# A change to a kernel

A Trainium2 kernel in raw Bass. Each change is traced through the code before it is run; then its result is given, and at the end why.

## The inputs

From the reference program:

~~~python
kernel_name = 'mk_recurrent_d1_jaxref_r4_dee1c3'
_drawn_inputs = setup_inputs
def setup_inputs(seed: int=0):
    np.random.seed(seed)
    _w = jnp.asarray
    def _L0_attn_setup():
        import jax, jax.numpy as jnp
        import numpy as np
        B, S, H = (4, 512, 512)
        key = jax.random.key(seed)
        k1, k2, k3 = jax.random.split(key, 3)
        xav_qkv = float(np.sqrt(6.0 / (H + 3 * H)))
        xav_out = float(np.sqrt(6.0 / (H + H)))
        return {'hidden_states': jax.random.normal(k1, (B, S, H), dtype=jnp.float32), 'w_qkv': jax.random.uniform(k2, (3 * H, H), minval=-xav_qkv, maxval=xav_qkv, dtype=jnp.float32), 'b_qkv': jnp.zeros((3 * H,), dtype=jnp.float32), 'w_out': jax.random.uniform(k3, (H, H), minval=-xav_out, maxval=xav_out, dtype=jnp.float32), 'b_out': jnp.zeros((H,), dtype=jnp.float32)}
    _L0_attn_in = _L0_attn_setup()
    def _L0_ffn_setup():
        import jax, jax.numpy as jnp
        import numpy as np
        TOP_K = 2
        EPS = 1e-06
        key = jax.random.key(seed)
        ks = jax.random.split(key, 5)
        B, S, D, E = (4, 512, 512, 8)
        sd = 1.0 / np.sqrt(D)
        return {'x': jax.random.normal(ks[0], (B, S, D), jnp.float32), 'router_w': jax.random.normal(ks[1], (D, E), jnp.float32) * sd, 'router_b': jnp.zeros((E,), jnp.float32), 'expert_w': jax.random.normal(ks[2], (E, D, D), jnp.float32) * sd, 'expert_b': jnp.zeros((E, D), jnp.float32), 'proj_w': jax.random.normal(ks[3], (D, D), jnp.float32) * sd, 'proj_b': jnp.zeros((D,), jnp.float32), 'norm_w': jnp.ones((D,), jnp.float32)}
    _L0_ffn_in = _L0_ffn_setup()
    _d = {'L0_attn_hidden_states': _L0_attn_in['hidden_states'], 'L0_attn_w_qkv': _L0_attn_in['w_qkv'], 'L0_attn_b_qkv': _L0_attn_in['b_qkv'], 'L0_attn_w_out': _L0_attn_in['w_out'], 'L0_attn_b_out': _L0_attn_in['b_out'], 'L0_ffn_router_w': _L0_ffn_in['router_w'], 'L0_ffn_router_b': _L0_ffn_in['router_b'], 'L0_ffn_expert_w': _L0_ffn_in['expert_w'], 'L0_ffn_expert_b': _L0_ffn_in['expert_b'], 'L0_ffn_proj_w': _L0_ffn_in['proj_w'], 'L0_ffn_proj_b': _L0_ffn_in['proj_b'], 'L0_ffn_norm_w': _L0_ffn_in['norm_w']}
    _x0 = _d['L0_attn_hidden_states']
    _d['L0_attn_hidden_states'] = jax.random.normal(jax.random.fold_in(jax.random.key(seed), 1), (2, 1024, 512), dtype=_x0.dtype)
    del _x0
    return _d
def setup_inputs(seed=0):
    import zlib
    import numpy as np
    out = dict(_drawn_inputs(seed))
    spreads = {'L0_attn_b_qkv': (0.0, 0.1),
     'L0_attn_b_out': (0.0, 0.1),
     'L0_ffn_router_b': (0.0, 0.446),
     'L0_ffn_expert_b': (0.0, 0.8),
     'L0_ffn_proj_b': (0.0, 0.387),
     'L0_ffn_norm_w': (1.0, 0.2)}
    factors = {}
    for name, (base, spread) in spreads.items():
        noise = np.random.default_rng([zlib.crc32(name.encode()), seed]).standard_normal(out[name].shape)
        drawn = base * np.exp(spread * noise) if base else spread * noise
        out[name] = jnp.asarray(drawn.astype(out[name].dtype))
    for name, factor in factors.items():
        out[name] = (out[name] * factor).astype(out[name].dtype)
    return out
~~~

## The kernel

This version passes the check below. Parts that the changes do not touch are left out, as marked.

~~~python
from contextlib import ExitStack
import concourse.bass as bass
from concourse import mybir
P = 128
F32 = mybir.dt.float32
F32R = mybir.dt.float32r
I32 = mybir.dt.int32
ALU = mybir.AluOpType
ACT = mybir.ActivationFunctionType
AX = mybir.AxisListType
ds = bass.ds
LN_EPS = 1e-5
# ... lines 13 to 16 left out
        self.eng, self.sem, self.base, self.k, self.total = eng, sem, 0, 0, 0
# ... lines 18 to 21 left out
    def enter(self, turn, steps):
        self.total = self.base + self.k
        self.base, self.k, self.steps = self.total + turn * steps, 0, steps
    def leave(self, turns):
        assert self.k == self.steps, (self.k, self.steps)
        self.base, self.k = self.total + turns * self.steps, 0
def gated_attention_moe(nc, x, w_qkv, b_qkv, w_out_t, b_out, router_w, router_b,
                        expert_w, expert_b, proj_w, proj_b, norm_w, out):
    B, S, D = x.shape
    E = router_w.shape[1]
    T = B * S
    KC = D // P
    G = T // P
    GB = S // P
    QB = 4
    NB = GB // QB
    NP = E + 2
    SLOT_TILES = 2 * T // P + E
    EARLY = 3
    SCALE = float(D) ** -0.5
    assert D == KC * P == 512 and GB % QB == 0 and SLOT_TILES % 2 == 0
    x_v = x.rearrange("b (t p) h -> b p t h", p=P)
    x_g = x.rearrange("b (t p) h -> (b t) p h", p=P)
    out_g = out.rearrange("b (t p) h -> (b t) p h", p=P)
    wqkv_v = w_qkv.rearrange("(w c p) h -> w p c h", w=3, p=P)
# ... lines 47 to 49 left out
    xn_d = nc.dram_tensor("xn_scratch", (T, D), F32).ap()
    s_d = nc.dram_tensor("s_scratch", (T, D), F32).ap()
    y_d = nc.dram_tensor("y_scratch", (SLOT_TILES * P, D), F32).ap()
    tab_d = nc.dram_tensor("slot_token", (SLOT_TILES * P, 1), I32).ap()
# ... lines 54 to 60 stand in the diff
        def sem(name):
            return ctx.enter_context(nc.semaphore(name))
        def sems(name, n):
            return [sem(f"{name}{i}") for i in range(n)]
# ... lines 65 to 70 left out
        ids = sb("ids", [P, G], I32)
# ... lines 72 to 74 left out
        stats = sb("stats", [P, GB, 6])
        mean = sb("mean", [P, G])
        rstd = sb("rstd", [P, G])
        shift = sb("shift", [P, G])
# ... lines 79 to 83 left out
        sbias = sb("sbias", [P, D])
        w1 = sb("w1", [P, G])
# ... lines 86 to 91 stand in the diff
        idv = sb("idv", [P, 1], I32)
        st_h = sb("st_h", [P, 2, KC, P], F32R)
        st_l = sb("st_l", [P, 2, KC, P], F32R)
        xb = sb("xb", [P, GB, D])
        wraw = xb[:, :, :].rearrange("p (a c) n -> p a c n", a=2)
        xn = sb("xn", [P, 2, D])
        with ExitStack() as a:
            wkeep = sb("wkeep", [P, EARLY - 1, 2, KC, D], F32R, a)
            nw_h = sb("nw_h", [P, KC, D], F32R, a)
            nw_l = sb("nw_l", [P, KC, D], F32R, a)
            xt_h = sb("xt_h", [P, KC, S], F32R, a)
            xt_l = sb("xt_l", [P, KC, S], F32R, a)
            v_h = sb("v_h", [P, GB, D], F32R, a)
            v_l = sb("v_l", [P, GB, D], F32R, a)
            mw_h = sb("mw_h", [P, KC, D], F32R, a)
            mw_l = sb("mw_l", [P, KC, D], F32R, a)
# ... lines 108 to 111 left out
            prob = sb("prob", [P, S], F32, a)
            so = sb("so", [P, 2, D], F32, a)
# ... lines 114 to 119 stand in the diff
            pw_l = sb("pw_l", [P, KC, D], F32R, a)
# ... lines 121 to 131 stand in the diff
            z = sb("z", [P, R, D], F32, a)
# ... lines 133 to 138 stand in the diff
        with ExitStack() as a:
            route = sb("route", [P, 10, G, E], F32, a)
# ... lines 141 to 143 left out
        sc = ctx.enter_context(nc.psum_tensor("sc", [P, 2, 2, 512], F32))
        tp = ctx.enter_context(nc.psum_tensor("tp", [P, 2, KC, P], F32))
# ... lines 146 to 152 stand in the diff
        fold_h = sem("fold_h")
        fold_l = sem("fold_l")
        pre = sem("pre")
        vecs = sem("vecs")
        pre_done = sem("pre_done")
        dv = sem("dv")
        xn_ready = sem("xn_ready")
        xn_st = sems("xn_st", 2)
# ... lines 161 to 167 stand in the diff
        ab_hi = sem("ab_hi")
        ab_read = sem("ab_read")
# ... lines 170 to 172 left out
        ptr_done = sem("ptr_done")
        pt_hi = sem("pt_hi")
        pt_lo = sem("pt_lo")
        so_st = sems("so_st", 2)
# ... lines 177 to 182 left out
        scat = sem("scat")
        we_in = sems("we_in", 2)
        wr_in = sems("wr_in", 2)
        w_split = sem("w_split")
# ... lines 187 to 202 stand in the diff
        c_lo = sem("c_lo")
        xp_in = sem("xp_in")
# ... lines 205 to 208 left out
        m_done = sem("m_done")
        o_done = sem("o_done")
        o_st = sems("o_st", 4)
# ... lines 212 to 214 left out
        PEEL = E
        @block.sync
        def _(sp):
            sp.sem_inc(so_st[0], 16)
# ... lines 219 to 235 stand in the diff
                        sp.dma_start(s_g[ds(GB * b + QB * i + j, 1), :, :].rearrange("a p n -> p (a n)"),
                                     so[:, j % 2, :]).then_inc(so_st[j % 2], 16)
            def load_late(n):
                e = EARLY + n
                if n < 2:
                    sp.wait_ge(w_split, 2 * (e - 1))
                else:
# ... lines 243 to 277 stand in the diff
            sp.dma_start(nrm_bc[:, :], norm_w.rearrange("(a n) -> a n", a=1).to_broadcast([P, D]))\
# ... lines 279 to 301 stand in the diff
                sp.wait_ge(xn_st[q], 8 * G)
                sp.wait_ge(y_st[q], 8 * SLOT_TILES)
        @block.gpsimd
        def _(pool):
# ... lines 306 to 319 left out
            pool.iota(ids[:, :], [[P, G]], base=0, channel_multiplier=1).then_inc(const, 1)
            link(pool.memset(zeros[:, :], 0))
            pool.dma_start(tab_d.rearrange("(p i) a -> p (i a)", p=P), zeros[:, :]).then_inc(zero_out, 16)
# ... lines 323 to 325 left out
            link(pool.memset(rb_bc[:, :], 0.0))
# ... lines 327 to 351 stand in the diff
                pool.wait_ge(we_in[e % 2], 16 * (e // 2 + 1))
                pool.tensor_copy(W[:, e, 0, :, :], wraw[:, e % 2, :, :]).then_inc(w_split, 1)
                pool.wait_ge(w_split, 2 * e + 1)
                pool.tensor_tensor(W[:, e, 1, :, :], wraw[:, e % 2, :, :], W[:, e, 0, :, :], ALU.subtract)\
                    .then_inc(w_split, 1)
# ... lines 357 to 440 stand in the diff
                with act.Fori(0, NB) as i:
# ... lines 442 to 445 left out
                    def pt_split(j):
                        act.wait_ge(ptr_done, 1 + g0 + QB * i + j + 1)
# ... lines 448 to 458 left out
            def g_split(i, h):
                act.wait_ge(g_t, i + 1)
                nc.scalar.copy(st_h[:, h, :, :], tp[:, h, :, :]).then_inc(g_hi, 1)
            def silu(i, h):
                act.wait_ge(ab_read, 2 + 24 * B + i + 1)
                nc.scalar.activation(yt[:, h, :], yt[:, h, :], ACT.Silu).then_inc(silu_d, 1)
            def w_high(n):
                e = EARLY + n
                act.wait_ge(wr_in[e % 2], 16 * (n // 2 + 1))
# ... lines 468 to 474 stand in the diff
                    w_high(i)
# ... lines 476 to 484 left out
            def c_split(g, h):
                act.wait_ge(c_t, g + 1)
                nc.scalar.copy(st_h[:, h, :, :], tp[:, h, :, :]).then_inc(c_hi, 1)
            def squares(g, q):
                act.wait_ge(ab_read, 2 + 24 * B + SLOT_TILES + g + 1)
                nc.scalar.activation(sq[:, q % 2, :], yy[:, q, :], ACT.Square,
                                     accum_out=small[:, 0, q:q + 1]).then_inc(sq_d, 1)
            def gate(g, q):
# ... lines 493 to 500 stand in the diff
                    if more:
                        normalise(g + k + 2, (q + k + 2) % R)
                    squares(g + k, q + k)
                    if more:
# ... lines 505 to 510 stand in the diff
            c_split(1, 1)
            with act.Fori(0, G // R - 1) as i:
# ... lines 513 to 517 left out
        def _(dve):
# ... lines 519 to 532 left out
            vec.tensor_tensor(prod, bcols[:, 0, :], bcols[:, 1, :], ALU.mult).then_inc(pre, 1)
            for c in range(KC):
# ... lines 535 to 546 stand in the diff
                a, v = small[:, 0, 0:GB], small[:, 1, 0:GB]
                link(vec.tensor_tensor(a, me, mo, ALU.subtract))
                link(vec.tensor_tensor(a, a, a, ALU.mult))
                link(vec.tensor_tensor(v, ve, vo, ALU.add))
                link(vec.tensor_scalar(a, a, 0.25, LN_EPS, ALU.mult, ALU.add))
                link(vec.scalar_tensor_tensor(v, v, 1.0 / D, a, ALU.mult, ALU.add))
                link(vec.tensor_tensor(m, me, mo, ALU.add))
# ... lines 554 to 568 stand in the diff
                                  rb_bc[:, :], ALU.add).then_inc(lg_read, 1)
            def v_lo(b, t, h):
# ... lines 571 to 582 stand in the diff
                vec.tensor_reduce(rb_bc[:, E:E + 1], ab[:, 0, 2 * KC:3 * KC], AX.X, ALU.add).then_inc(pre_done, 1)
                link(vec.tensor_tensor(sbias[:, :], ab[:, 1, :], bo_bc, ALU.add))
                link(vec.tensor_copy(rw_h[:, :, :], rw[:, :, :]))
                vec.tensor_tensor(rw_l[:, :, :], rw[:, :, :], rw_h[:, :, :], ALU.subtract).then_inc(pre_done, 1)
                dve.wait_ge(pre_done, 3)
            def choose():
                dve.wait_ge(lg_read, G)
                L = logits[:, :, 0:E]
                row = lambda n: small[:, n, :]
# ... lines 592 to 641 left out
                link(vec.tensor_tensor(wide(7), wide(7), wide(5), ALU.add))
                for onehot, pos in ((wide(1), pos1), (wide(3), pos2)):
# ... lines 644 to 669 stand in the diff
                with dve.Fori(0, NB) as i:
                    link.enter(i, 3 * QB)
                    for c in range(KC):
                        dve.wait_ge(ab_hi, 16 * b + 8 + KC * i + c + 1)
                        vec.scalar_tensor_tensor(t_l[:, c, :], ab[:, c % 2, :], tb[:, c:c + 1], t_h[:, c, :],
                                                 ALU.add, ALU.subtract).then_inc(ab_read, 1)
# ... lines 676 to 734 left out
            g_low(SLOT_TILES - 1, 1)
# ... lines 736 to 744 stand in the diff
                vec.tensor_tensor(st_l[:, h, :, :], tp[:, h, :, :], st_h[:, h, :, :], ALU.subtract).then_inc(c_lo, 1)
            def add_product(g, q):
                dve.wait_ge(xp_done, g + 1)
                dve.wait_ge(ab_full, 24 * B + SLOT_TILES + g + 1)
                vec.tensor_tensor(yy[:, q, :], ab[:, q % 2, :], xp[:, q, :], ALU.add).then_inc(ab_read, 1)
# ... lines 750 to 759 stand in the diff
                rsqrt(r, ms, t)
                for k in range(2):
                    dve.wait_ge(o_st[q + k], 4 * (g - q) + 16)
                    vec.scalar_tensor_tensor(z[:, q + k, :], yy[:, q + k, :], r[:, k:k + 1], nrm_bc[:, :],
# ... lines 764 to 782 stand in the diff
                nc.tensor.matmul(dst, lh, rh, start=start, stop=False)
                nc.tensor.matmul(dst, lh, rl, start=False, stop=False)
                return nc.tensor.matmul(dst, ll, rh, start=False, stop=stop)
            def transpose_tile(src, h):
                for c in range(KC):
# ... lines 788 to 805 stand in the diff
                        nc.tensor.matmul(ab[:, 0, m * KC + n:m * KC + n + 1], left[:, c, n * P:(n + 1) * P],
                                         bcols[:, col, c:c + 1], start=(c == 0), stop=(c == KC - 1))
            nc.tensor.matmul(ab[:, 0, 2 * KC:3 * KC], ones[:, :], prod, start=True, stop=True)
            for c in range(KC):
                last = nc.tensor.matmul(ab[:, 1, :], bvb[:, c, :], raw[3][:, c, :], start=(c == 0), stop=(c == KC - 1))
            last.then_inc(vecs, 1)
            for b in range(B):
                g0 = GB * b
# ... lines 814 to 818 left out
                def tile_products(g, t, h, first=False):
                    pe.wait_ge(lo_done, g + 1)
                    if not first:
                        pe.wait_ge(lg_read, g - 1)
                    for c in range(KC):
                        last = product(sc[:, h, 0, 0:NP], st_h[:, h, c, :], st_l[:, h, c, :],
                                       rw_h[:, c, :], rw_l[:, c, :], c == 0, c == KC - 1)
                    last.then_inc(rt_done, 1)
                    pe.wait_ge(ab_read, 24 * b + t + 1)
                    for c in range(KC):
                        last = product(ab[:, h, :], st_h[:, h, c, :], st_l[:, h, c, :],
                                       nw_h[:, c, :], nw_l[:, c, :], c == 0, c == KC - 1)
                    last.then_inc(ab_full, 1)
                if b:
# ... lines 833 to 839 stand in the diff
                for h in range(2):
                    turn(g0 + h + 1, 1 - h, b == 0 and h == 0)
                    tile_products(g0 + h, h, h, b == 0)
                with pe.Fori(1, GB // 2 - 1) as i:
                    for h in range(2):
                        turn(g0 + 2 * i + h + 1, 1 - h)
                        tile_products(g0 + 2 * i + h, 2 * i + h, h)
# ... lines 847 to 852 stand in the diff
                    nc.tensor.matmul(sc[:, 0, 0, 0:G * E], tri[:, :], chosen, start=True, stop=True)
# ... lines 854 to 860 stand in the diff
                    def scores(j):
                        a = g0 + QB * i + j
                        pe.wait_ge(exp_done, a + 1)
                        for c in range(KC):
                            if j == 0:
                                pe.wait_ge(ab_read, use + 2 + c + 1)
                            for m in range(2):
                                last = product(sc[:, j % 2, m, :], t_h[:, c, j * P:(j + 1) * P],
# ... lines 869 to 886 left out
                    for n in range(KC):
# ... lines 888 to 893 left out
                        last.then_inc(ab_full, 1)
# ... lines 895 to 902 left out
                    attend(1)
# ... lines 904 to 914 stand in the diff
                pe.wait_ge(ab_read, 24 * B + i + 1)
                for c in range(KC):
                    rh = W[:, ds(e, 1), 0, c, :].rearrange("p a n -> p (a n)")
                    rl = W[:, ds(e, 1), 1, c, :].rearrange("p a n -> p (a n)")
                    last = product(ab[:, h, :], st_h[:, h, c, :], st_l[:, h, c, :], rh, rl, c == 0, c == KC - 1)
# ... lines 920 to 939 stand in the diff
                    pe.wait_ge(c_lo, g - 1)
                transpose_tile(comb[:, q, :], q % 2).then_inc(c_t, 1)
            def project(g, h):
                pe.wait_ge(c_lo, g + 1)
                pe.wait_ge(ab_read, 24 * B + SLOT_TILES + g + 1)
                for c in range(KC):
                    last = product(ab[:, h, :], st_h[:, h, c, :], st_l[:, h, c, :],
                                   pw_h[:, c, :], pw_l[:, c, :], c == 0, c == KC - 1)
                last.then_inc(ab_full, 1)
            pe.wait_ge(g_lo, SLOT_TILES)
# ... lines 950 to 961 left out
def kernel(**inputs):
# ... lines 963 to 967 left out
    D = x.shape[-1]
# ... lines 969 to 989 left out
~~~

## The check

Each version is built for the chip and then run in the instruction-level simulator with its race detector on. The run must end, and the outputs must be finite and agree with the reference within bounds. A version can fail by a data race, a semaphore race, a deadlock, NaN or inf, wrong values, a read of memory that it has not written, or a refusal by the build. The simulator fills memory that was never written with NaN and refuses most reads of bytes that still belong to an earlier tile. The race detector takes semaphore waits and drains, with what follows from them, as order. Queue order serves between TensorE's matmuls and transposes, except in the row-tile case below; on another engine it does not order a compute instruction's write after an earlier compute instruction's read, whatever the distance. It also counts as data races, when nothing orders them, two engines on one PSUM bank and 32-partition quadrant, reads included; two matmuls from different row tiles of one tiling mode into one bank and quadrant; and two Pool instructions in which different Q7 cores both read or both write the same 16 partitions, the cores being counted from each operand's start partition. A wait on an engine's compute instruction covers its earlier compute instructions. Most reads of SBUF or PSUM bytes last written under another tensor's name are refused, padding included.

## Change 1, to the kernel above

~~~diff
--- before.py
+++ after.py
@@ -54,7 +54,6 @@
     xn_g = xn_d.rearrange("(g p) h -> g p h", p=P)
     s_g = s_d.rearrange("(g p) h -> g p h", p=P)
     y_g = y_d.rearrange("(g p) h -> g p h", p=P)
-    tab_g = tab_d.rearrange("(g p) h -> g p h", p=P)
     with ExitStack() as ctx:
         def sb(name, shape, dt=F32, stack=ctx):
             return stack.enter_context(nc.sbuf_tensor(name, shape, dt))
@@ -86,6 +85,9 @@
         w2 = sb("w2", [P, G])
         pos1 = sb("pos1", [P, G], I32)
         pos2 = sb("pos2", [P, G], I32)
+        cell1 = sb("cell1", [P, G], I32)
+        cell2 = sb("cell2", [P, G], I32)
+        token = sb("token", [P, SLOT_TILES], I32)
         texp = sb("texp", [P, SLOT_TILES], I32)
         idx = sb("idx", [P, 8], I32)
         zeros = sb("zeros", [P, SLOT_TILES], I32)
@@ -114,6 +116,11 @@
         with ExitStack() as a:
             raw = [sb(f"raw_{n}", [P, KC, D], F32, a) for n in ("q", "k", "v", "o")]
         with ExitStack() as a:
+            sb("raw_qk", [P, 2, KC, D], F32, a)
+            xb1 = sb("xb1", [P, GB, D], F32, a)
+        xbs = (xb, xb1)
+        assert B == 2 and GB == 2 * KC
+        with ExitStack() as a:
             W = sb("W", [P, E, 2, KC, D], F32R, a)
             bias_e = sb("bias_e", [P, E, D], F32, a)
             pw_h = sb("pw_h", [P, KC, D], F32R, a)
@@ -121,11 +128,11 @@
             xg = sb("xg", [P, 2, D], F32, a)
             yt = sb("yt", [P, 2, D], F32, a)
         with ExitStack() as a:
-            R = 4
-            xf = sb("xf", [P, R, D], F32, a)
-            sf = sb("sf", [P, R, D], F32, a)
-            y1 = sb("y1", [P, R, D], F32, a)
-            y2 = sb("y2", [P, R, D], F32, a)
+            R, RY = 4, 8
+            xf = sb("xf", [P, G, D], F32, a)
+            sf = sb("sf", [P, G, D], F32, a)
+            y1 = sb("y1", [P, RY, D], F32, a)
+            y2 = sb("y2", [P, RY, D], F32, a)
             comb = sb("comb", [P, R, D], F32, a)
             xp = sb("xp", [P, R, D], F32, a)
             yy = sb("yy", [P, R, D], F32, a)
@@ -133,6 +140,7 @@
             pb_bc = sb("pb_bc", [P, D], F32, a)
             nrm_bc = sb("nrm_bc", [P, D], F32, a)
             sq = sb("sq", [P, 2, D], F32, a)
+        rows = (xn[:, 0, :], xn[:, 1, :], xg[:, 0, :], xg[:, 1, :])
         bvb = prob[:, 0:KC * P].rearrange("p (c n) -> p c n", c=KC)
         bo_bc = so[:, 0, :]
         prod = so[:, 1, 0:KC]
@@ -146,7 +154,7 @@
         ab = ctx.enter_context(nc.psum_tensor("ab", [P, 2, D], F32))
         w_in = sems("w_in", 4)
         vec_in = sem("vec_in")
-        x_in = sem("x_in")
+        x_in = sems("x_in", 2)
         const = sem("const")
         zero_out = sem("zero_out")
         fold = sem("fold")
@@ -161,7 +169,8 @@
         t_done = sem("t_done")
         hi_done = sem("hi_done")
         lo_done = sem("lo_done")
-        copied = sem("copied")
+        xh_done = sem("xh_done")
+        xl_done = sem("xl_done")
         rt_done = sem("rt_done")
         lg_read = sem("lg_read")
         ab_full = sem("ab_full")
@@ -187,16 +196,17 @@
         w_hi = sem("w_hi")
         w_lo = sem("w_lo")
         be_in = sem("be_in")
-        ix_in = sems("ix_in", 2)
-        xg_in = sems("xg_in", 2)
+        ix_in = sem("ix_in")
+        xg_in = sems("xg_in", 4)
         g_t = sem("g_t")
         g_hi = sem("g_hi")
         g_lo = sem("g_lo")
         silu_d = sem("silu_d")
         y_st = sems("y_st", 2)
-        fin_in = sems("fin_in", 4)
+        fin_x = sems("fin_x", G // 4)
+        fin_s = sems("fin_s", G // 4)
         vec2_in = sem("vec2_in")
-        y_in = sems("y_in", 4)
+        y_in = sems("y_in", 8)
         c_done = sem("c_done")
         c_t = sem("c_t")
         c_hi = sem("c_hi")
@@ -219,17 +229,23 @@
             sp.sem_inc(so_st[1], 16)
             for q in range(R):
                 sp.sem_inc(o_st[q], 16)
-            sp.dma_start(xb[:, :, :], x_v[0]).then_inc(x_in, 16)
-            for n in range(4):
+            for n in (2, 3):
                 sp.dma_start(raw[n][:, :, :], wqkv_v[n] if n < 3 else wout_v).then_inc(w_in[n], 16)
+            for h in range(2):
+                sp.dma_start(xb[:, h * GB // 2:(h + 1) * GB // 2, :], x_v[0][:, h * GB // 2:(h + 1) * GB // 2, :])\
+                    .then_inc(x_in[h], 16)
+            for n in (0, 1):
+                sp.dma_start(raw[n][:, :, :], wqkv_v[n]).then_inc(w_in[n], 16)
+            sp.wait_ge(vecs, 1)
+            for h in range(2):
+                sp.dma_start(xb1[:, h * GB // 2:(h + 1) * GB // 2, :], x_v[1][:, h * GB // 2:(h + 1) * GB // 2, :])\
+                    .then_inc(x_in[h], 16)
             for b in range(B):
                 with sp.Fori(0, GB // 2) as i:
                     for h in range(2):
                         sp.wait_ge(xn_ready, GB * b + 2 * i + h + 1)
                         sp.dma_start(xn_g[ds(GB * b + 2 * i + h, 1), :, :].rearrange("a p n -> p (a n)"),
                                      xn[:, h, :]).then_inc(xn_st[h], 16)
-                if b + 1 < B:
-                    sp.dma_start(xb[:, :, :], x_v[b + 1]).then_inc(x_in, 16)
                 with sp.Fori(0, NB) as i:
                     for j in range(QB):
                         sp.wait_ge(ab_read, 2 + 24 * b + 8 + 8 * i + 4 + j + 1)
@@ -243,35 +259,25 @@
                     sp.wait_ge(w_lo, n - 1)
                 sp.dma_start(wraw[:, e % 2, :, :], expert_v[e] if e < E else proj_v)\
                     .then_inc(wr_in[e % 2], 16)
-            def load_index(i, h):
-                sp.dma_start(idx[:, h:h + 1], tab_g[ds(i, 1), :, :].rearrange("a p n -> p (a n)"))\
-                    .then_inc(ix_in[h], 16)
             def store_y(i, h):
                 sp.wait_ge(silu_d, i + 1)
                 sp.dma_start(y_g[ds(i, 1), :, :].rearrange("a p n -> p (a n)"), yt[:, h, :])\
                     .then_inc(y_st[h], 16)
-            def expert_step(i, j, h):
-                sp.wait_ge(xg_in[h], 16 * j)
-                load_index(i + 2, h)
-                store_y(i, h)
+            sp.wait_ge(scat, 32 * G)
+            sp.dma_start(token[:, :], tab_d.rearrange("(p i) a -> p (i a)", p=P)).then_inc(ix_in, 16)
             sp.wait_ge(s_done, G)
             sp.dma_start(bias_e[:, :, :].rearrange("p e f -> p (e f)"),
                          expert_b.rearrange("e f -> (e f)").rearrange("(a n) -> a n", a=1)
                          .to_broadcast([P, E * D])).then_inc(be_in, 16)
             load_late(0)
             load_late(1)
-            sp.wait_ge(scat, 32 * G)
-            load_index(0, 0)
-            load_index(1, 1)
             for i in range(PEEL):
                 if i + 2 < LATE:
                     load_late(i + 2)
-                expert_step(i, i // 2 + 1, i % 2)
-            with sp.Fori(PEEL // 2, SLOT_TILES // 2 - 1) as i:
+                store_y(i, i % 2)
+            with sp.Fori(PEEL // 2, SLOT_TILES // 2) as i:
                 for h in range(2):
-                    expert_step(2 * i + h, i + 1, h)
-            for h in range(2):
-                store_y(SLOT_TILES - 2 + h, h)
+                    store_y(2 * i + h, h)
             sp.wait_ge(ab_full, 24 * B + SLOT_TILES)
             sp.dma_start(pb_bc[:, :], proj_b.rearrange("(a n) -> a n", a=1).to_broadcast([P, D]))\
                 .then_inc(vec2_in, 16)
@@ -279,23 +285,16 @@
                 .then_inc(vec2_in, 16)
             for q in range(2):
                 sp.wait_ge(so_st[q], 16 + 8 * G)
-            def load_fin(g, q):
-                sp.dma_start(xf[:, q, :], x_g[ds(g, 1), :, :].rearrange("a p n -> p (a n)"))\
-                    .then_inc(fin_in[q], 16)
-                sp.dma_start(sf[:, q, :], s_g[ds(g, 1), :, :].rearrange("a p n -> p (a n)"))\
-                    .then_inc(fin_in[q], 16)
-            def store_out(g, q):
-                sp.wait_ge(o_done, g + 1)
-                sp.dma_start(out_g[ds(g, 1), :, :].rearrange("a p n -> p (a n)"), z[:, q, :])\
-                    .then_inc(o_st[q], 16)
-            for q in range(R):
-                load_fin(q, q)
-            with sp.Fori(0, G // R - 1) as i:
+            x_all, s_all = (v.rearrange("g p n -> p g n") for v in (x_g, s_g))
+            for n in range(G // R):
+                w = slice(R * n, R * n + R)
+                sp.dma_start(xf[:, w, :], x_all[:, w, :]).then_inc(fin_x[n], 16)
+                sp.dma_start(sf[:, w, :], s_all[:, w, :]).then_inc(fin_s[n], 16)
+            with sp.Fori(0, G // R) as i:
                 for q in range(R):
-                    store_out(R * i + q, q)
-                    load_fin(R * i + q + R, q)
-            for q in range(R):
-                store_out(G - R + q, q)
+                    sp.wait_ge(o_done, R * i + q + 1)
+                    sp.dma_start(out_g[ds(R * i + q, 1), :, :].rearrange("a p n -> p (a n)"), z[:, q, :])\
+                        .then_inc(o_st[q], 16)
             for q in range(R):
                 sp.wait_ge(o_st[q], 16 + 16 * (G // R))
             for q in range(2):
@@ -327,25 +326,12 @@
             pool.dma_start(rw[:, :, 0:E], router_w.rearrange("(c p) e -> p c e", p=P)).then_inc(vec_in, 16)
             pool.dma_start(rb_bc[:, 0:E], router_b.rearrange("(a n) -> a n", a=1).to_broadcast([P, E]))\
                 .then_inc(vec_in, 16)
-            for b in range(B):
-                with pool.Fori(0, GB // 2) as i:
-                    for h in range(2):
-                        pool.wait_ge(lo_done, GB * b + 2 * i + h + 1)
-                        pool.tensor_copy(xt_h[:, :, ds((2 * i + h) * P, P)], st_h[:, h, :, :]).then_inc(copied, 1)
-                        pool.tensor_copy(xt_l[:, :, ds((2 * i + h) * P, P)], st_l[:, h, :, :]).then_inc(copied, 1)
             pool.wait_ge(routed, 1)
             pool.wait_ge(zero_out, 16)
-            with pool.Fori(0, G) as g:
-                link.enter(g, 3)
-                link(pool.tensor_copy(idx[:, 2:3], pos1[:, ds(g, 1)]))
-                link(pool.tensor_copy(idx[:, 3:4], pos2[:, ds(g, 1)]))
-                link(pool.tensor_copy(idv[:, :], ids[:, ds(g, 1)]))
-                pool.nop(nofuse=True)
-                for c in (2, 3):
-                    pool.indirect_dma_start(tab_d, bass.IndirectOffsetOnAxis(idx[:, c:c + 1], 0),
-                                            idv[:, :], None).then_inc(scat, 16)
-                pool.wait_ge(scat, 32 * g + 32)
-            link.leave(G)
+            for g in range(G):
+                for pos in (cell1, cell2):
+                    pool.indirect_dma_start(tab_d, bass.IndirectOffsetOnAxis(pos[:, g:g + 1], 0),
+                                            ids[:, g:g + 1], None).then_inc(scat, 16)
             for e in range(2):
                 pool.dma_start(wraw[:, e, :, :], expert_v[e]).then_inc(we_in[e % 2], 16)
             for e in range(EARLY):
@@ -357,84 +343,83 @@
                 if e + 2 < EARLY:
                     pool.wait_ge(w_split, 2 * e + 2)
                     pool.dma_start(wraw[:, e % 2, :, :], expert_v[e + 2]).then_inc(we_in[e % 2], 16)
-            def gather(h, n):
-                pool.wait_ge(ix_in[h], 16 * n)
+            def gather(i, q):
+                link(pool.tensor_copy(idx[:, q:q + 1], token[:, ds(i, 1)]))
                 pool.nop(nofuse=True)
-                pool.indirect_dma_start(xg[:, h, :], None, xn_d,
-                                        bass.IndirectOffsetOnAxis(idx[:, h:h + 1], 0)).then_inc(xg_in[h], 16)
-            pool.wait_ge(ptr_done, 1 + G)
+                pool.indirect_dma_start(rows[q], None, xn_d,
+                                        bass.IndirectOffsetOnAxis(idx[:, q:q + 1], 0)).then_inc(xg_in[q], 16)
             for q in range(2):
                 pool.wait_ge(xn_st[q], 8 * G)
-            gather(0, 1)
+            pool.wait_ge(ix_in, 16)
+            gather(0, 0)
             gather(1, 1)
-            with pool.Fori(0, SLOT_TILES // 2 - 1) as i:
-                for h in range(2):
-                    pool.wait_ge(g_t, 2 * i + h + 1)
-                    gather(h, i + 2)
+            pool.wait_ge(ptr_done, 1 + G)
+            gather(2, 2)
+            gather(3, 3)
+            with pool.Fori(0, SLOT_TILES // 4 - 1) as i:
+                link.enter(i, 4)
+                for q in range(4):
+                    pool.wait_ge(g_t, 4 * i + q + 1)
+                    gather(4 * i + q + 4, q)
+            link.leave(SLOT_TILES // 4 - 1)
             for q in range(2):
                 pool.wait_ge(y_st[q], 8 * SLOT_TILES)
             def gather_y(g, q):
-                link(pool.tensor_copy(idx[:, 2 * q:2 * q + 1], pos1[:, ds(g, 1)]))
-                link(pool.tensor_copy(idx[:, 2 * q + 1:2 * q + 2], pos2[:, ds(g, 1)]))
-                pool.nop(nofuse=True)
                 for n, y in enumerate((y1, y2)):
                     pool.indirect_dma_start(y[:, q, :], None, y_d,
-                                            bass.IndirectOffsetOnAxis(idx[:, 2 * q + n:2 * q + n + 1], 0))\
+                                            bass.IndirectOffsetOnAxis((pos1, pos2)[n][:, g:g + 1], 0))\
                         .then_inc(y_in[q], 16)
             def residual(g, q):
                 pool.wait_ge(xp_in, g + 1)
                 pool.tensor_tensor(xp[:, q, :], xp[:, q, :], pb_bc[:, :], ALU.add).then_inc(xp_done, 1)
             def add_x(g, q):
                 pool.wait_ge(m_done, g + 1)
-                pool.tensor_tensor(z[:, q, :], z[:, q, :], xf[:, q, :], ALU.add).then_inc(o_done, 1)
-            def last_step(g, q, before=True, after=True, next_=True):
-                if next_:
-                    residual(g + 1, (q + 1) % R)
-                if after:
-                    pool.wait_ge(c_done, g + 1)
-                    gather_y(g + R, q)
-                if before:
-                    add_x(g - 2, (q - 2) % R)
-            for q in range(R):
+                pool.tensor_tensor(z[:, q, :], z[:, q, :], xf[:, ds(g, 1), :].rearrange("p a n -> p (a n)"), ALU.add)\
+                    .then_inc(o_done, 1)
+            for q in range(RY):
                 gather_y(q, q)
             pool.wait_ge(vec2_in, 32)
             residual(0, 0)
-            for q in range(R):
-                last_step(q, q, before=q >= 2)
-            with pool.Fori(1, G // R - 1) as i:
-                link.enter(i - 1, 2 * R)
-                for q in range(R):
-                    last_step(R * i + q, q)
-                link.leave(G // R - 2)
-            for q in range(R):
-                last_step(G - R + q, q, after=False, next_=q + 1 < R)
+            for g in range(G):
+                if g + 1 < G:
+                    residual(g + 1, (g + 1) % R)
+                if g + RY < G:
+                    pool.wait_ge(c_done, g + 1)
+                    gather_y(g + RY, g % RY)
+                if g >= 2:
+                    add_x(g - 2, (g - 2) % R)
             for q in range(2):
                 add_x(G - 2 + q, R - 2 + q)
         @block.scalar
         def _(act):
             act.sem_inc(exp_done, 2)
-            for n in range(2 * KC):
+            def fold_high(n):
                 act.wait_ge(fold, n + 1)
-                dst = (mw_h if n < KC else nw_h)[:, n % KC, :]
+                dst = (nw_h if n < KC else mw_h)[:, n % KC, :]
                 nc.scalar.copy(dst, sc[:, (n % 4) // 2, n % 2, :]).then_inc(fold_h, 1)
+            for n in range(KC):
+                fold_high(n)
             for b in range(B):
-                def hi(g, h, first=False):
+                def hi(g, t, h):
                     act.wait_ge(t_done, g + 1)
-                    if not first:
-                        act.wait_ge(copied, 2 * g - 2)
                     nc.scalar.copy(st_h[:, h, :, :], tp[:, h, :, :]).then_inc(hi_done, 1)
+                    act.wait_ge(hi_done, g + 1)
+                    nc.scalar.copy(xt_h[:, :, ds(t * P, P)], st_h[:, h, :, :]).then_inc(xh_done, 1)
                 def v_hi(g, t, h):
                     act.wait_ge(ab_full, 24 * b + t + 1)
                     nc.scalar.copy(v_h[:, ds(t, 1), :].rearrange("p a n -> p (a n)"), ab[:, h, :]).then_inc(ab_hi, 1)
                 g0 = GB * b
-                hi(g0, 0, b == 0)
-                hi(g0 + 1, 1, b == 0)
+                hi(g0, 0, 0)
+                hi(g0 + 1, 1, 1)
                 with act.Fori(0, GB // 2 - 1) as i:
                     for h in range(2):
                         v_hi(g0 + 2 * i + h, 2 * i + h, h)
-                        hi(g0 + 2 * i + h + 2, h)
+                        hi(g0 + 2 * i + h + 2, 2 * i + h + 2, h)
                 for h in range(2):
                     v_hi(g0 + GB - 2 + h, GB - 2 + h, h)
+                if b == 0:
+                    for n in range(KC, 2 * KC):
+                        fold_high(n)
                 if b == B - 1:
                     act.wait_ge(gate_d, 1)
                     nc.scalar.activation(small[:, 10, :], small[:, 9, :], ACT.Exp).then_inc(gate_e, 1)
@@ -468,7 +453,7 @@
                 dst = W[:, e, 0, :, :] if e < E else pw_h[:, :, :]
                 nc.scalar.copy(dst, wraw[:, e % 2, :, :]).then_inc(w_hi, 1)
             act.wait_ge(ab_full, 24 * B)
-            act.wait_ge(copied, 2 * G)
+            act.wait_ge(xl_done, G)
             g_split(0, 0)
             for i in range(PEEL):
                 if i < LATE:
@@ -493,8 +478,7 @@
                 act.wait_ge(z_done, g + 1)
                 nc.scalar.activation(z[:, q, :], z[:, q, :], ACT.Silu).then_inc(g_done, 1)
             def normalise(g, q):
-                act.wait_ge(fin_in[q], 8 * (g - q) + 32)
-                nc.scalar.activation(xp[:, q, :], xf[:, q, :], ACT.Identity, bias=shift[:, ds(g, 1)],
+                nc.scalar.activation(xp[:, q, :], xf[:, ds(g, 1), :].rearrange("p a n -> p (a n)"), ACT.Identity, bias=shift[:, ds(g, 1)],
                                      scale=rstd[:, ds(g, 1)]).then_inc(xp_in, 1)
             def last_pair(g, q, more=True):
                 for k in range(2):
@@ -505,6 +489,8 @@
                         c_split(g + k + 2, k)
                 gate(g, q)
                 gate(g + 1, q + 1)
+            for n in range(G // R):
+                act.wait_ge(fin_x[n], 16)
             normalise(0, 0)
             normalise(1, 1)
             c_split(0, 0)
@@ -535,12 +521,13 @@
                 vec.tensor_scalar(bvb[:, c, :], ones[:, :], bcols[:, 2, c:c + 1], None, ALU.mult).then_inc(pre, 1)
             def batch_stats(b):
                 g0 = GB * b
-                dve.wait_ge(x_in, 16 * (b + 1))
-                with dve.Fori(0, GB) as t:
-                    link.enter(t, 1)
-                    link(vec.bn_stats(stats[:, ds(t, 1), :].rearrange("p a s -> p (a s)"),
-                                      xb[:, ds(t, 1), :].rearrange("p a n -> p (a n)")))
-                link.leave(GB)
+                for h in range(2):
+                    dve.wait_ge(x_in[h], 16 * (b + 1))
+                    with dve.Fori(0, GB // 2) as t:
+                        link.enter(t, 1)
+                        link(vec.bn_stats(stats[:, ds(t + h * (GB // 2), 1), :].rearrange("p a s -> p (a s)"),
+                                          xbs[b][:, ds(t + h * (GB // 2), 1), :].rearrange("p a n -> p (a n)")))
+                    link.leave(GB // 2)
                 me, mo = stats[:, :, 1], stats[:, :, 4]
                 ve, vo = stats[:, :, 2], stats[:, :, 5]
                 m, r = mean[:, g0:g0 + GB], rstd[:, g0:g0 + GB]
@@ -554,15 +541,19 @@
                 link(vec.tensor_scalar(m, m, 0.5, None, ALU.mult))
                 rsqrt(r, v, a)
                 link(vec.scalar_tensor_tensor(shift[:, g0:g0 + GB], m, -1.0, r, ALU.mult, ALU.mult))
-            def normalise(g, t, h, first=False):
+            def normalise(b, t, h, first=False):
+                g = GB * b + t
                 if not first:
                     dve.wait_ge(t_done, g - 1)
                     dve.wait_ge(xn_st[h], 8 * (g - h))
-                vec.tensor_scalar(xn[:, h, :], xb[:, ds(t, 1), :].rearrange("p a n -> p (a n)"),
+                vec.tensor_scalar(xn[:, h, :], xbs[b][:, ds(t, 1), :].rearrange("p a n -> p (a n)"),
                                   mean[:, ds(g, 1)], rstd[:, ds(g, 1)], ALU.subtract, ALU.mult).then_inc(xn_ready, 1)
-            def lo(g, h):
+            def lo(b, t, h):
+                g = GB * b + t
                 dve.wait_ge(hi_done, g + 1)
                 vec.tensor_tensor(st_l[:, h, :, :], tp[:, h, :, :], st_h[:, h, :, :], ALU.subtract).then_inc(lo_done, 1)
+                dve.wait_ge(lo_done, g + 1)
+                vec.tensor_copy(xt_l[:, :, ds(t * P, P)], st_l[:, h, :, :]).then_inc(xl_done, 1)
             def read_logits(g, h):
                 dve.wait_ge(rt_done, g + 1)
                 vec.tensor_tensor(logits[:, ds(g, 1), :].rearrange("p a n -> p (a n)"), sc[:, h, 0, 0:NP],
@@ -571,12 +562,12 @@
                 dve.wait_ge(ab_hi, 16 * b + t + 1)
                 vec.tensor_tensor(v_l[:, ds(t, 1), :].rearrange("p a n -> p (a n)"), ab[:, h, :],
                                   v_h[:, ds(t, 1), :].rearrange("p a n -> p (a n)"), ALU.subtract).then_inc(ab_read, 1)
-            def fold_low():
-                for n in range(2 * KC):
-                    dve.wait_ge(fold_h, n + 1)
-                    h, l = (mw_h, mw_l) if n < KC else (nw_h, nw_l)
-                    vec.tensor_tensor(l[:, n % KC, :], sc[:, (n % 4) // 2, n % 2, :], h[:, n % KC, :], ALU.subtract)\
-                        .then_inc(fold_l, 1)
+            def fold_low(n):
+                dve.wait_ge(fold_h, n + 1)
+                h, l = (nw_h, nw_l) if n < KC else (mw_h, mw_l)
+                vec.tensor_tensor(l[:, n % KC, :], sc[:, (n % 4) // 2, n % 2, :], h[:, n % KC, :], ALU.subtract)\
+                    .then_inc(fold_l, 1)
+            def fold_biases():
                 dve.wait_ge(vecs, 1)
                 vec.tensor_copy(tb[:, :], ab[:, 0, 0:KC]).then_inc(pre_done, 1)
                 link(vec.tensor_copy(rw[:, :, E], ab[:, 0, KC:2 * KC]))
@@ -644,26 +635,37 @@
                     link(vec.tensor_tensor(wide(8), wide(7), onehot, ALU.mult))
                     link(vec.tensor_reduce(row(1), wide(8), AX.X, ALU.add))
                     link(vec.tensor_copy(pos[:, :], row(1)))
+                    at, cell = row(2).bitcast(I32), (cell1 if pos is pos1 else cell2)
+                    link(vec.tensor_scalar(at, pos[:, :], P - 1, None, ALU.bitwise_and))
+                    link(vec.tensor_scalar(cell[:, :], pos[:, :], P.bit_length() - 1, None, ALU.logical_shift_right))
+                    link(vec.scalar_tensor_tensor(cell[:, :], at, float(SLOT_TILES), cell[:, :], ALU.mult, ALU.add))
                 dve.sem_inc(routed, 1)
+            batch_stats(0)
+            normalise(0, 0, 0, True)
+            normalise(0, 1, 1, True)
+            for n in range(KC):
+                fold_low(n)
+            fold_biases()
             for b in range(B):
                 g0 = GB * b
-                batch_stats(b)
-                normalise(g0, 0, 0, b == 0)
-                normalise(g0 + 1, 1, 1, b == 0)
-                if b == 0:
-                    fold_low()
-                lo(g0, 0)
+                lo(b, 0, 0)
                 with dve.Fori(0, GB // 2 - 1) as i:
                     for h in range(2):
                         t = 2 * i + h
-                        normalise(g0 + t + 2, t + 2, h)
-                        lo(g0 + t + 1, 1 - h)
+                        normalise(b, t + 2, h)
+                        lo(b, t + 1, 1 - h)
                         read_logits(g0 + t, h)
                         v_lo(b, t, h)
-                lo(g0 + GB - 1, 1)
+                lo(b, GB - 1, 1)
                 for h in range(2):
                     read_logits(g0 + GB - 2 + h, h)
                     v_lo(b, GB - 2 + h, h)
+                if b + 1 < B:
+                    batch_stats(b + 1)
+                    normalise(b + 1, 0, 0)
+                    normalise(b + 1, 1, 1)
+                    for n in range(KC, 2 * KC):
+                        fold_low(n)
                 if b == B - 1:
                     choose()
                 dve.wait_ge(lg_read, g0 + GB)
@@ -736,9 +738,9 @@
             add_bias(SLOT_TILES - 2, 0)
             add_bias(SLOT_TILES - 1, 1)
             def combine(g, q):
-                dve.wait_ge(y_in[q], 8 * (g - q) + 32)
+                dve.wait_ge(y_in[q], 4 * (g - q) + 32)
                 link(vec.tensor_scalar(y1[:, q, :], y1[:, q, :], w1[:, ds(g, 1)], None, ALU.mult))
-                vec.scalar_tensor_tensor(comb[:, q, :], y2[:, q, :], w2[:, ds(g, 1)], y1[:, q, :],
+                vec.scalar_tensor_tensor(comb[:, q % R, :], y2[:, q, :], w2[:, ds(g, 1)], y1[:, q, :],
                                          ALU.mult, ALU.add).then_inc(c_done, 1)
             def c_low(g, h):
                 dve.wait_ge(c_hi, g + 1)
@@ -750,10 +752,11 @@
             def last_pair(g, q, more=True):
                 for k in range(2):
                     if more:
-                        combine(g + k + 2, (q + k + 2) % R)
-                    add_product(g + k, q + k)
+                        combine(g + k + 2, (q + k + 2) % RY)
+                    add_product(g + k, (q + k) % R)
                     if more:
                         c_low(g + k + 2, k)
+                q = q % R
                 ms, r, t = (small[:, n, q:q + 2] for n in (1, 2, 3))
                 dve.wait_ge(sq_d, g + 2)
                 link(vec.tensor_scalar(ms, small[:, 0, q:q + 2], 1.0 / D, RMS_EPS, ALU.mult, ALU.add))
@@ -764,19 +767,17 @@
                                              ALU.mult, ALU.mult).then_inc(z_done, 1)
                 for k in range(2):
                     dve.wait_ge(g_done, g + k + 1)
-                    vec.tensor_tensor(z[:, q + k, :], z[:, q + k, :], sf[:, q + k, :], ALU.mult).then_inc(m_done, 1)
+                    vec.tensor_tensor(z[:, q + k, :], z[:, q + k, :],
+                                      sf[:, ds(g + k, 1), :].rearrange("p a n -> p (a n)"), ALU.mult).then_inc(m_done, 1)
             dve.wait_ge(vec2_in, 32)
+            for n in range(G // R):
+                dve.wait_ge(fin_s[n], 16)
             combine(0, 0)
             combine(1, 1)
             c_low(0, 0)
             c_low(1, 1)
-            with dve.Fori(0, G // R - 1) as i:
-                link.enter(i, 2 * (2 + 1 + 14))
-                last_pair(R * i, 0)
-                last_pair(R * i + 2, 2)
-            link.leave(G // R - 1)
-            last_pair(G - R, 0)
-            last_pair(G - 2, 2, more=False)
+            for g in range(0, G, 2):
+                last_pair(g, g % RY, more=g + 2 < G)
         @block.tensor
         def _(pe):
             def product(dst, lh, ll, rh, rl, start, stop):
@@ -788,18 +789,18 @@
                     last = nc.tensor.transpose(tp[:, h, c, :], src[:, c * P:(c + 1) * P], ident[:, :])
                 return last
             pe.sem_inc(ptr_done, 1)
-            for n in range(2 * KC):
-                left, right = (raw[0], raw[1]) if n < KC else (raw[2], raw[3])
-                if n % KC == 0:
-                    for m in range(2):
-                        pe.wait_ge(w_in[(n // KC) * 2 + m], 16)
-                if n >= 4:
-                    pe.wait_ge(fold_l, n - 3)
-                for c in range(KC):
-                    last = nc.tensor.matmul(sc[:, (n % 4) // 2, n % 2, :], left[:, c, (n % KC) * P:(n % KC + 1) * P],
-                                            right[:, c, :], start=(c == 0), stop=(c == KC - 1))
-                last.then_inc(fold, 1)
+            def fold_weights(first, left, right):
+                for n in range(first, first + KC):
+                    for c in range(KC):
+                        last = nc.tensor.matmul(sc[:, (n % 4) // 2, n % 2, :], left[:, c, (n % KC) * P:(n % KC + 1) * P],
+                                                right[:, c, :], start=(c == 0), stop=(c == KC - 1))
+                    last.then_inc(fold, 1)
+            for n in (2, 3):
+                pe.wait_ge(w_in[n], 16)
+            fold_weights(0, raw[2], raw[3])
             pe.wait_ge(pre, 1 + KC)
+            for n in (0, 1):
+                pe.wait_ge(w_in[n], 16)
             for m, (left, col) in enumerate(((raw[1], 0), (raw[0], 1))):
                 for n in range(KC):
                     for c in range(KC):
@@ -833,7 +834,7 @@
                     pe.wait_ge(pt_lo, 1 + g0)
                 turn(g0, 0, b == 0)
                 if b == 0:
-                    pe.wait_ge(fold_l, 2 * KC)
+                    pe.wait_ge(fold_l, KC)
                     pe.wait_ge(pre_done, 3)
                 else:
                     pe.wait_ge(exp_done, 2 + g0)
@@ -847,6 +848,10 @@
                 turn(g0 + GB - 1, 1)
                 for h in range(2):
                     tile_products(g0 + GB - 2 + h, GB - 2 + h, h)
+                if b == 0:
+                    pe.wait_ge(lg_read, GB)
+                    fold_weights(KC, raw[0], raw[1])
+                    pe.wait_ge(fold_l, 2 * KC)
                 if b == B - 1:
                     pe.wait_ge(a_done, 1)
                     chosen = route[:, 4, :, :].rearrange("p g e -> p (g e)")
@@ -854,7 +859,8 @@
                     nc.tensor.matmul(sc[:, 1, 0, 0:G * E], ones[:, :], chosen, start=True, stop=True).then_inc(cnt, 1)
                     pe.wait_ge(cnt_read, 1)
                 pe.wait_ge(lg_read, g0 + GB)
-                pe.wait_ge(copied, 2 * (g0 + GB))
+                pe.wait_ge(xh_done, g0 + GB)
+                pe.wait_ge(xl_done, g0 + GB)
                 pe.wait_ge(ab_read, 2 + 24 * b + GB)
                 with pe.Fori(0, NB) as i:
                     use = 24 * b + 8 + 8 * i
@@ -904,11 +910,11 @@
                     turn_probs(3)
                     attend(2)
                     attend(3)
-            def turn_rows(i, h, j, first=False):
-                pe.wait_ge(xg_in[h], 16 * j)
+            def turn_rows(i, q, j, first=False):
+                pe.wait_ge(xg_in[q], 16 * (j + 1))
                 if not first:
                     pe.wait_ge(g_lo, i - 1)
-                transpose_tile(xg[:, h, :], h).then_inc(g_t, 1)
+                transpose_tile(rows[q], q % 2).then_inc(g_t, 1)
             def expert(i, h):
                 e = pe.value_load(texp[0:1, ds(i, 1)], min_val=0, max_val=E - 1)
                 pe.wait_ge(g_lo, i + 1)
@@ -920,20 +926,21 @@
                 last.then_inc(ab_full, 1)
             pe.wait_ge(routed, 1)
             pe.wait_ge(pt_lo, 1 + G)
-            turn_rows(0, 0, 1, True)
+            turn_rows(0, 0, 0, True)
             for i in range(PEEL):
-                turn_rows(i + 1, (i + 1) % 2, (i + 1) // 2 + 1, i == 0)
+                turn_rows(i + 1, (i + 1) % 4, (i + 1) // 4, i == 0)
                 pe.wait_ge(w_split, 2 * min(i + 1, EARLY))
                 if i >= EARLY:
                     pe.wait_ge(w_lo, i + 1 - EARLY)
                 expert(i, i % 2)
-            with pe.Fori(PEEL // 2, SLOT_TILES // 2 - 1) as i:
-                for h in range(2):
-                    turn_rows(2 * i + h + 1, 1 - h, i + 1 + h)
-                    expert(2 * i + h, h)
-            turn_rows(SLOT_TILES - 1, 1, SLOT_TILES // 2)
-            expert(SLOT_TILES - 2, 0)
-            expert(SLOT_TILES - 1, 1)
+            with pe.Fori(PEEL // 4, SLOT_TILES // 4 - 1) as i:
+                for q in range(4):
+                    turn_rows(4 * i + q + 1, (q + 1) % 4, i + (q + 1) // 4)
+                    expert(4 * i + q, q % 2)
+            for q in range(4):
+                if q < 3:
+                    turn_rows(SLOT_TILES - 3 + q, q + 1, SLOT_TILES // 4 - 1)
+                expert(SLOT_TILES - 4 + q, q % 2)
             def turn_comb(g, q, first=False):
                 pe.wait_ge(c_done, g + 1)
                 if not first:
~~~

### Trace

1. Hunks in order.
 - `tab_g` is dropped. `cell1`, `cell2` and `token` are added.
 - `xb1` is placed behind a placeholder `raw_qk`. `RY=8`. `xf` and `sf` grow to G rows. `rows` names four gather buffers.
 - Semaphores: `x_in` becomes two, `copied` becomes `xh_done`/`xl_done`, `ix_in` becomes one, `xg_in` four, `fin_x`/`fin_s` four each, `y_in` eight.
 - SP: new load order, batch 1 of x loaded early into `xb1`, one token load, windowed loads of `xf`/`sf`.
 - Pool: xt copies removed, scatters unrolled without waits, four-deep gathers, unrolled last phase.
 - ACT/DVE: the xt copies move here; the folds split into two groups (`nw` first, `mw` after batch 0); `choose` computes cells.
 - PE: `fold_weights` split, four-row expert loop.

2. Constants: B=2, S=1024, D=512, so T=2048, G=16, GB=8, KC=4, SLOT_TILES=40. `B == 2 and GB == 2 * KC` holds. 40 is a multiple of 4.

3. Does `xb1` overwrite live bytes? Four raw tensors of 8 KiB make 32 KiB. `raw_qk` takes 16 KiB, so with sibling stacks `xb1` lies on `raw_v` and `raw_o`. SP waits `vecs` 1, set by the last matmul on `raw[3]`, and that covers the earlier `fold_weights(0, raw[2], raw[3])`. `raw[0]` and `raw[1]` stay intact for the second fold. Pool writes W over these bytes only after `routed`, which follows both batches' normalises. The bytes are safe.

4. Semaphore counts of the new x loads. SP issues, for h=0,1, `xb` halves with `.then_inc(x_in[h], 16)`, then raw q and k, then `sp.wait_ge(vecs, 1)`, then `xb1` halves with `.then_inc(x_in[h], 16)` again. DVE in `batch_stats(0)` does `dve.wait_ge(x_in[h], 16)`. Question: is the first load through `x_in[h]` known complete before the second is issued?
 The chain to `vecs`: PE waits `w_in[2]`, `w_in[3]`, `pre` 1+KC, `w_in[0]`, `w_in[1]`, then runs its matmuls. None of those is `x_in`. The printed `pre` increments are the `prod` product and the `bvb` scalings, both issued on DVE ahead of the call `batch_stats(0)`; their operands are `bcols` and `ones`. So `vecs` can reach 1 while the first x load is still in flight.

5. Could `w_in[0]` and `w_in[1]`, issued after x on the same queue, order it? The Trainium skill's DMA page says completion is not FIFO per issuing engine, and that two DMAs in flight sharing a semaphore can let a wait for 16 pass on the later one's increments before the earlier has landed. So `x_in[0] >= 16` can be met by a mix of the `xb` and `xb1` increments. In the earlier code the second x DMA came behind `xn_ready` waits up to GB, which follow DVE's own wait on `x_in`. That order is gone. The finding: two unordered increments can meet one wait, and `bn_stats` on `xb` could read early as a consequence. Lines 519 to 532 are not shown; a wait on `x_in` there would close it, but the printed waits on `x_in` are only in `batch_stats`.

6. Do other semaphores keep the spacing? `xg_in[q]`: the gather of tile 4i+q+4 waits `g_t` 4i+q+1, and that transpose waited `xg_in[q]`. `y_in[q]`: the second use waits `c_done`, which follows DVE's wait at 32; the second wait is 4*8+32=64. `fin_x` and `fin_s` have one DMA each. `scat` is waited only at its total, 32*16. All of these close.

7. xt copies. ACT's `hi(g)` writes `st_h[h]`, then reads it after `act.wait_ge(hi_done, g + 1)`. Is the read ended before `hi(g+2)` writes? `hi(g+1)` is followed by a wait on `hi_done` g+2, which covers the earlier copy of g. DVE's `lo` does the same through `lo_done`. PE waits `xh_done` and `xl_done` before scores. No race.

8. Folds. The first four write four separate `sc` banks, so they need no `fold_l` wait among themselves. Tile products wait `fold_l` KC. The second group waits `lg_read` GB, so `sc` is free; ACT reaches `fold_high(4)` after its `v_hi` calls, DVE after `batch_stats(1)` and two normalises. Those need `t_done` 7 and 8 and `xn_st` 64, which SP's four stores per half supply. No cycle.

9. Slot layout. Slot s goes to cell (s & 127)*40 + (s >> 7), and `token[p, i]` reads `tab_d[p*40 + i]`. The largest cell is 127*40+39=5079, below 5120 and exact in fp32. `row(2)` must be free inside `choose`; lines 592 to 641 are not shown.

10. Expert loop. Peel: `turn_rows(8, 0, 2)` waits `xg_in[0]` 48, its third gather. Loop i=2, q=0: tile 9, slot 1, waits 48. At i=8, q=3: tile 36, slot 0, j=9, waits 160, the tenth gather. The tail takes tiles 37 to 39 with j=9. Pool's loop of nine turns gathers tiles 4 to 39. Matches. `xn` as a gather target is safe: Pool waited `xn_st` 8*G, and `routed` follows the batch 1 transposes.

11. Last-phase overlay. `xf` and `sf` take 64 KiB, `y1`/`y2` 32, `comb`/`xp`/`yy`/`z` 32, so `pb_bc` starts at 128 KiB of the stack, where `bias_e` expert 0 lies (W takes 128). Does the `pb_bc` load race DVE's last `add_bias`? `store_y(39)` made SP wait `silu_d` 40, and each silu waited `ab_read` of its tile, which orders it. The stack ends at 136 KiB, below `pw_h` at 144. Closed.

12. Last phase. `comb[:, q % R, :]` and `small` columns keep modulus 4, and `o_st` waits use g-q with q reduced. Pool's read of `xf` follows `xp_in`, from ACT, which waited all `fin_x`. Fine.

13. Weighing. The rest shows no fault on the printed lines. The one fault met is in the first phase: both x loads increment `x_in[h]` with no order between the second load and DVE's first wait. The detector is expected to report a semaphore race there. The possible early read of `xb` is its consequence and ranks behind it. The remaining doubt is whether the simulator treats one queue's increments as ordered.

Verdict before the run: it fails with a semaphore race (chance of passing: 27 in 100).

### Result

The version passed the check.

## Why change 1 passed

A near version deadlocked:

~~~text
DeadlockException: Deadlock detected!
simulate(): machine quiescent with 18 timeline(s) still parked — deadlock:
  core 0 I-1868: parked on SemWait { wait: SyncWait { sync_type: semaphore, id: 120, ant_name: Some("hi_done"), wait_mode: sem_ge_imm, wait_value: Some(16), wait_reg: None }, receive_overhead_ns: 7 }
  core 0 I-364: parked on SemWait { wait: SyncWait { sync_type: semaphore, id: 141, ant_name: Some("routed"), wait_mode: sem_ge_imm, wait_value: Some(1), wait_reg: None }, receive_overhead_ns: 8 }
[cut]
~~~

From that version to this one:

~~~diff
--- before.py
+++ after.py
@@ -664,4 +664,5 @@
                     batch_stats(b + 1)
                     normalise(b + 1, 0, 0)
+                    normalise(b + 1, 1, 1)
                     for n in range(KC, 2 * KC):
                         fold_low(n)
~~~

The riskiest place is `x_in[h]`, raised by both batches' loads. SP issues the `xb` halves, then raw q and k, then `sp.wait_ge(vecs, 1)`, then the `xb1` halves. PE reaches `vecs` only after `pe.wait_ge(w_in[n], 16)` for n = 0 and 1.

The DMA page of the Trainium skill supplies the deciding rule. Each engine's semaphore increment lands only after all earlier writes from that engine, and k comes from the slowest dims. The `x_v` halves and `wqkv_v` both put 128 partitions first, so k = 16 for each. A full `w_in` therefore means that the `xb` data and its `x_in` increments have landed, and the two loads on `x_in[h]` are never in flight together. The pass agrees with this; a pass alone proves nothing about the chip.

The near version shows another count. Batch 1 needs eight normalises: two ahead of its loop and six inside it. Without `normalise(b + 1, 1, 1)`, `xn_ready` ends at 15, so the tile chain stops one short. `lo(b, GB - 1, 1)` then waits for `hi_done` 16, the value in the message, and `choose` never raises `routed`, on which the second parked instruction waits. The link from `xn_ready` to the transposes is likely, since `turn`'s body is not printed.

The trace in hindsight. Step 5 went wrong. It quoted "completion is not FIFO per issuing engine" and assumed that `w_in[0]` and `w_in[1]` therefore order nothing about the x loads before them. That caveat concerns a later DMA on fewer engines, such as k = 1 after k = 16. The same page states the strongly ordered increment, and `x_v`, `wqkv_v` and `raw[n][:, :, :]` show 128 partitions outermost, hence the same 16 engines. Computing k for the loads would have closed the suspicion before the run.

Step 4 was also too narrow: it dismissed the `w_in` waits because they do not name `x_in`. The semaphore race and the early `bn_stats` read forecast in step 13 both fall with this.

Step 8 checked the waits of the two batch 1 normalises but did not total `xn_ready`: 8 per batch, 16 in all, which is what the near version misses. Step 9 has a slip in its arithmetic: 127*40+39 is 5119, not 5079. That is still below 5120 and exact in fp32, so the conclusion of the step stands.

To carry over. When a change lets two DMAs share a semaphore, look for a wait on a DMA issued between them on the same queue, and compute k for each: with the earlier and the later DMA on one queue, each on all 16 engines with an increment of 16, the later full count covers the earlier data and increments. When prologue steps move out of a loop, total their increments against the last wait.
